# A change to a kernel

A Trainium2 kernel in raw Bass. Each change is traced through the code before it is run; then its result is given, and at the end why.

## The inputs

From the reference program:

~~~python
kernel_name = 'mk_adaln_d4_jaxref_r8_522ac5'
~~~

The reference program's inputs, by name, type and shape:

~~~text
L0_attn_x: float32 [16, 256, 128]
L0_attn_W_in: float32 [128, 512]
L0_attn_b_in: float32 [512]
L0_attn_conv_k: float32 [4, 1, 256]
L0_attn_conv_b: float32 [256]
L0_attn_A_log: float32 [256, 16]
L0_attn_W_xp: float32 [256, 48]
L0_attn_b_xp: float32 [48]
L0_attn_W_dt: float32 [16, 256]
L0_attn_b_dt: float32 [256]
L0_attn_D_ssm: float32 [256]
L0_attn_W_out: float32 [256, 128]
L0_attn_b_out: float32 [128]
L0_ffn_w_gate: float32 [352, 128]
L0_ffn_w_up: float32 [352, 128]
L0_ffn_w_down: float32 [128, 352]
L0_c: float32 [16, 128]
L0_wmod: float32 [128, 768]
L1_attn_Wq: float32 [128, 128]
L1_attn_bq: float32 [128]
L1_attn_Wk: float32 [128, 128]
L1_attn_bk: float32 [128]
L1_attn_Wv: float32 [128, 128]
L1_attn_bv: float32 [128]
L1_attn_Wo: float32 [128, 128]
L1_attn_bo: float32 [128]
L1_attn_lq1: float32 [16, 8]
L1_attn_lk1: float32 [16, 8]
L1_attn_lq2: float32 [16, 8]
L1_attn_lk2: float32 [16, 8]
L1_attn_gn_w: float32 [16, 8]
L1_attn_gn_b: float32 [16, 8]
L1_ffn_Wqkv: float32 [6, 128, 3072]
L1_ffn_q_scale: float32 [6, 64]
L1_ffn_k_scale: float32 [6, 64]
L1_ffn_Wo: float32 [6, 1024, 128]
L1_ffn_ln_g: float32 [6, 128]
L1_ffn_ln_b: float32 [6, 128]
L1_ffn_W1: float32 [6, 128, 682]
L1_ffn_b1: float32 [6, 682]
L1_ffn_W2: float32 [6, 341, 128]
L1_ffn_b2: float32 [6, 128]
L1_c: float32 [16, 128]
L1_wmod: float32 [128, 768]
L2_attn_Wq: float32 [128, 128]
L2_attn_bq: float32 [128]
L2_attn_Wk: float32 [128, 32]
L2_attn_bk: float32 [32]
L2_attn_Wv: float32 [128, 32]
L2_attn_bv: float32 [32]
L2_attn_Wo: float32 [128, 128]
L2_attn_bo: float32 [128]
L2_ffn_router_w: float32 [128, 8]
L2_ffn_router_b: float32 [8]
L2_ffn_routed_w1: float32 [8, 128, 64]
L2_ffn_routed_w3: float32 [8, 128, 64]
L2_ffn_routed_w2: float32 [8, 64, 128]
L2_ffn_shared_w1: float32 [2, 128, 64]
L2_ffn_shared_w3: float32 [2, 128, 64]
L2_ffn_shared_w2: float32 [2, 64, 128]
L2_c: float32 [16, 128]
L2_wmod: float32 [128, 768]
L3_attn_w_q: float32 [1024, 128]
L3_attn_w_k: float32 [1024, 128]
L3_attn_w_v: float32 [1024, 128]
L3_attn_w_o: float32 [128, 1024]
L3_ffn_w1: float32 [512, 128]
L3_ffn_b1: float32 [512]
L3_ffn_w2: float32 [128, 512]
L3_ffn_b2: float32 [128]
L3_c: float32 [16, 128]
L3_wmod: float32 [128, 768]
~~~

## The kernel

This version passes the check below. Parts that the changes do not touch are left out, as marked.

~~~python
import itertools
from contextlib import ExitStack
import numpy as np
import concourse.bass as bass
from concourse import mybir
P = 128
ALU = mybir.AluOpType
ACT = mybir.ActivationFunctionType
AX = mybir.AxisListType
F32 = mybir.dt.float32
BF16 = mybir.dt.bfloat16
I32 = mybir.dt.int32
# ... lines 13 to 32 left out
def open_core(nc, ctx, x_in):
    core = Core()
    core.nc, core.ctx = nc, ctx
    core.B, core.S, core.D = x_in.shape
    def sb(name, shape, dt=F32):
        return ctx.enter_context(nc.sbuf_tensor(name, shape, dt))
    core.x = sb("x", [P, core.B, core.S])
    core.mod = sb("mod", [P, LAYERS, 6, core.B])
    core.ident = sb("ident", [P, P])
    core.mean_w = sb("mean_w", [P, P])
    core.center_w = sb("center_w", [P, P])
    core.eps = sb("eps", [P, 1])
    return core
def stage_load(core, T):
    nc, B, S = core.nc, core.B, core.S
    TT = B * S // P
    with ExitStack() as ctx:
        sg = Signals(nc, ctx, "ld")
        def sb(name, shape, dt=F32):
            return ctx.enter_context(nc.sbuf_tensor(name, shape, dt))
# ... lines 53 to 67 left out
        def _(sp):
            sp.dma_start(xin[:, :, :], T["L0_attn_x"].rearrange("b (t p) d -> p (b t) d", p=P)).then_inc(sg["x_in"], 16)
            for l in range(LAYERS):
                sp.dma_start(wmod[:, l, :], T[f"L{l}_wmod"]).then_inc(sg["w_in"], 16)
        @block.scalar
        def _(act):
            for l in range(LAYERS):
                with nc.allow_non_contiguous_dma("small"):
                    act.dma_start(cT[:, l, :], T[f"L{l}_c"].rearrange("b d -> d b")).then_inc(sg["c_in"], 16)
# ... lines 77 to 79 left out
        def _(pool):
            pool.memset(core.ident[:, :], 0.0).then_inc(sg["zero"], 1)
# ... lines 82 to 84 left out
            pool.affine_select(out=core.ident[:, :], in_=core.ident[:, :], compare_op=ALU.not_equal, fill=1.0,
                               base=0, pattern=[[-1, P]], channel_multiplier=1).then_inc(sg["ident"], 1)
            pool.wait_ge(sg["ident"], 1)
            pool.wait_ge(sg["const"], 2)
            pool.tensor_tensor(core.center_w[:, :], core.ident[:, :], core.mean_w[:, :], ALU.subtract).then_inc(sg["const"], 1)
        @block.tensor
        def _(pe):
            pe.wait_ge(sg["ident"], 1)
            pe.wait_ge(sg["x_in"], 16)
            for g in range(groups):
                if g >= 2:
                    pe.wait_ge(sg["x_copied"], g - 1)
                for t in range(4):
                    last = pe.transpose(ps_x[:, g % 2, t, :], xin[:, 4 * g + t, :], core.ident[:, :])
# ... lines 99 to 135 left out
def stage_store(core, out):
    nc, B, S = core.nc, core.B, core.S
    TT = B * S // P
    groups = TT // 4
    with ExitStack() as ctx:
        sg = Signals(nc, ctx, "st")
# ... lines 142 to 147 left out
        def _(pe):
            for g in range(groups):
                if g >= 2:
                    pe.wait_ge(sg["x_copied"], g - 1)
                for t in range(4):
                    c = 4 * g + t
                    last = pe.transpose(ps_x[:, g % 2, t, :], x_flat[:, c * P:(c + 1) * P], core.ident[:, :])
# ... lines 155 to 166 left out
def wait(eng, sem, value):
    if not isinstance(value, int) or value > 0:
        eng.wait_ge(sem, value)
def engine_loop(eng, start, end):
    return eng.bass.Fori(start, end, engines=bass.OrderedEngineSet([eng.engine]), hint_back_edge=True)
def pairs(eng, count, body):
# ... lines 173 to 175 left out
    if count > 2:
        with engine_loop(eng, 1, count // 2) as i:
            body(2 * i, 0)
            body(2 * i + 1, 1)
class AdaNorm:
    def __init__(self, core, ctx, sg, layer, shift, scale, buffers=None):
        nc = core.nc
        self.core, self.sg, self.layer, self.shift, self.scale = core, sg, layer, shift, scale
        self.items = core.B // 2
        W = self.W = 2 * core.S
        self.h = ctx.enter_context(nc.sbuf_tensor(f"h{layer}{shift}", [P, core.B, core.S], F32))
        self.sq, self.rstd = buffers or [ctx.enter_context(nc.sbuf_tensor(f"{name}{layer}{shift}", [P, depth, W], F32))
                                         for name, depth in (("sq", 2), ("rstd", 4))]
        with ExitStack() as passing:
            self.cen = passing.enter_context(nc.psum_tensor(f"cen{layer}{shift}", [P, 4, W], F32))
            self.var = passing.enter_context(nc.psum_tensor(f"var{layer}{shift}", [P, 2, W], F32))
# ... lines 192 to 194 left out
        sg, core = self.sg, self.core
# ... lines 196 to 207 left out
        nc, sg, core = self.core.nc, self.sg, self.core
# ... lines 209 to 223 left out
    def dve(self, dve, between=lambda n: None):
        nc, sg, core = self.core.nc, self.sg, self.core
        between(0)
        for m in range(self.items):
# ... lines 228 to 232 left out
            for b in (2 * m, 2 * m + 1):
                last = nc.vector.tensor_scalar(self.h[:, b, :], self.h[:, b, :], core.mod[:, self.layer, self.scale, b:b + 1],
                                               core.mod[:, self.layer, self.shift, b:b + 1], ALU.mult, ALU.add)
            last.then_inc(sg["h"], 1)
def add_residual(core, sg, dve, n, tmp, b, layer, gate):
    xb = core.x[:, bass.ds(b, 1), :].rearrange("p b s -> p (b s)")
    return core.nc.vector.scalar_tensor_tensor(out=xb, in0=tmp, scalar=core.mod[:, layer, gate, bass.ds(b, 1)],
                                               in1=xb, op0=ALU.mult, op1=ALU.add)
def items_loop(eng, count, body):
    body(0, 0)
    if count > 1:
        with engine_loop(eng, 1, count) as n:
            body(n, None)
class SmallHeads:
    H, DH = 16, 8
    def __init__(self, core, ctx, sg, name, causal, v_cols):
        nc, S = core.nc, core.S
        self.core, self.sg, self.causal, self.v_cols = core, sg, causal, v_cols
        def sb(n, shape, dt=F32):
            return ctx.enter_context(nc.sbuf_tensor(f"{name}_{n}", shape, dt))
# ... lines 253 to 264 left out
        if causal:
            self.identb = sb("identb", [P, P], BF16)
            self.maskf = sb("maskf", [P, P])
            self.mask = sb("mask", [P, P], BF16)
# ... lines 269 to 274 left out
    def pool_consts(self, pool):
        sg, nc = self.sg, self.core.nc
# ... lines 277 to 281 left out
        pool.tensor_copy(self.mask[:, :], self.maskf[:, :]).then_inc(sg["mask"], 1)
        pool.tensor_copy(self.identb[:, :], self.core.ident[:, :]).then_inc(sg["mask"], 1)
    def pe(self, pe, n, j):
        sg, H = self.sg, self.H
        def scores(h):
            g, r = h // 4, 32 * (h % 4)
            wait(pe, sg["exp"], H * n + h - 2)
            for qt in range(2):
                ks = self.keys(qt)
                last = pe.matmul(self.ps_s[:, h % 3, qt, 0:ks], self.q[r:r + 8, j, g, qt * P:(qt + 1) * P],
                                 self.k[r:r + 8, j, g, 0:ks], start=True, stop=not self.causal, tile_position=(r, 0))
                if self.causal:
                    last = pe.matmul(self.ps_s[:, h % 3, qt, ks - P:ks], self.identb[:, :], self.mask[:, :],
                                     start=False, stop=True)
            last.then_inc(sg["scores"], 1)
        def turn(h):
            pe.wait_ge(sg["exp"], H * n + h + 1)
            wait(pe, sg["probT"], H * n + h - 1)
            for qt, kt in self.blocks:
                last = pe.transpose(self.ps_t[:, h % 2, kt, qt * P:(qt + 1) * P],
                                    self.prob[:, h % 3, qt, kt * P:(kt + 1) * P], self.core.ident[:, :])
# ... lines 303 to 321 left out
        nc, sg, H = self.core.nc, self.sg, self.H
# ... lines 323 to 345 left out
        nc, sg, H = self.core.nc, self.sg, self.H
# ... lines 347 to 356 left out
    def dve_out(self, dve, n, j, recip, out):
        nc, sg, H = self.core.nc, self.sg, self.H
# ... lines 359 to 363 left out
        for qt in range(2):
            last = nc.vector.tensor_tensor(out[:, qt, :, :], self.ps_o[:, qt, :, :],
                                           recip[:, :, qt:qt + 1].to_broadcast([P, H, self.DH]), ALU.mult)
        last.then_inc(sg["heads_out"], 1)
def shape_constants(T):
    f32 = np.float32
    out = {}
    S, DH, H = T["L0_attn_x"].shape[1], 8, 16
    freq = np.exp(-(np.arange(0, DH, 2, dtype=f32) / f32(DH)) * np.log(f32(10000.0)))
    angle = (np.arange(S, dtype=f32)[:, None] * freq).astype(f32).astype(np.float64)
    rope = np.zeros((P, 3, S), f32)
    for r in range(4):
        for d in range(DH):
# ... lines 377 to 379 left out
            for to in (d, DH + d):
                rope[32 * r + to, 1], rope[32 * r + to, 2] = cos, sin
        rope[32 * r + 2 * DH, 1] = 1.0
    out["L2_rope"] = rope
    def spread(w, swap, group):
        to = np.zeros(w.shape[:-1] + (4, P), w.dtype)
        for h in range(H):
            src = (h // 4 if group else h) * DH
            for d in range(DH):
                to[..., h // 4, 32 * (h % 4) + d] = w[..., src + (d ^ 1 if swap else d)]
        return to
# ... lines 391 to 394 left out
    same = lambda v: twice(v, v)
    out["L2_w_k"] = np.stack([same(spread(wk, s == 1, True)) for s in range(2)], 1)
    b = np.stack([same(spread(bk, s == 1, True)).T for s in range(2)], 1)
# ... lines 398 to 401 left out
    out["L2_w13"] = np.stack([np.concatenate([pair(T[f"L2_ffn_routed_w{k}"]), pair(T[f"L2_ffn_shared_w{k}"])], 1)
                              for k in (1, 3)], 1)
    rows = lambda w: w.reshape(2, w.shape[0] // 2, -1, P).transpose(1, 0, 2, 3).reshape(-1, P, P)
    w2 = np.concatenate([rows(T["L2_ffn_routed_w2"]), rows(T["L2_ffn_shared_w2"])], 0)
# ... lines 406 to 409 left out
    out["L0_cols"] = np.stack([by_tile(T["L0_attn_" + k]) for k in ("conv_b", "b_dt", "D_ssm")]).transpose(2, 0, 1).copy()
    N2 = 2 * T["L0_attn_A_log"].shape[1]
    out["mamba_sel"] = np.repeat(np.eye(N2, dtype=f32)[:, :, None], P, axis=2)
    DIM, WIN = 64, 32
# ... lines 414 to 418 left out
    zoom = base[None] ** ((tok - S // 2) / (WIN // 2)).astype(np.float64)[:, None]
    rope = np.zeros((S, 2, 2, DIM), np.float64)
    for a, m in enumerate((8.0 * zoom, 1.0 / zoom)):
        c, s = np.cos(ang) * m, np.sin(ang) * m
        rope[:, a, 0] = np.concatenate([c, c], 1)
        rope[:, a, 1] = np.concatenate([-s, s], 1)
    out["L1_rope"] = np.ascontiguousarray((2.0 ** LIFT * rope).reshape(2, P, 2, 2, DIM).transpose(1, 0, 2, 3, 4)).astype(f32)
    i, c = (np.arange(P) % WIN)[:, None], np.arange(2 * WIN)[None]
# ... lines 427 to 433 stand in the diff
    wv = T["L1_ffn_Wqkv"][:, :, 2 * H * DIM:]
    out["L1_wvT"] = np.ascontiguousarray(wv.reshape(wv.shape[0], P, H // 2, P).transpose(0, 3, 2, 1).reshape(wv.shape[0], P, -1))
    FF = T["L1_ffn_W2"].shape[1]
    FT = (FF + P - 1) // P
    LL = qs.shape[0]
# ... lines 439 to 441 left out
    out["L1_vecs"] = np.concatenate([np.stack([T["L1_ffn_ln_g"], T["L1_ffn_ln_b"], T["L1_ffn_b2"]], 2),
                                     tiles(T["L1_ffn_b1"][:, :FF]), tiles(T["L1_ffn_b1"][:, FF:])], 2)
    out["L3_w_oT"] = np.ascontiguousarray(T["L3_attn_w_o"].T)
    w = np.zeros((P, 2, 4, P), f32)
    b = np.zeros((P, 2, 4), f32)
# ... lines 447 to 451 left out
    out["L1_cols"] = np.stack([T["L1_attn_bo"], T["L1_attn_gn_w"].reshape(-1), T["L1_attn_gn_b"].reshape(-1)], 1)
    lvec = np.zeros((P, 4, 4, DH), f32)
# ... lines 454 to 459 left out
def stage_binary_ffn(core, T):
    nc, B, S = core.nc, core.B, core.S
# ... lines 462 to 464 left out
    with ExitStack() as ctx:
        sg = Signals(nc, ctx, "bf")
        def sb(name, shape, dt=F32):
            return ctx.enter_context(nc.sbuf_tensor("bf_" + name, shape, dt))
# ... lines 469 to 492 left out
        def _(pe):
            pe.wait_ge(sg["w_bin"], 1)
            for k in range(2):
                for t in range(HT):
                    last = pe.transpose(ps_w[:, k, t, :], raw[:, k, t, :], core.ident[:, :])
# ... lines 498 to 560 left out
class Quantizer:
    STEPS = 11
    def __init__(self, core, sb, sg, name, blocks):
        self.nc, self.sg, self.name = core.nc, sg, name
# ... lines 565 to 572 left out
        nc, sg, name = self.nc, self.sg, self.name
# ... lines 574 to 577 left out
    def pool(self, pool, n):
        sg, name = self.sg, self.name
        pool.wait_ge(sg[name + "_sign"], n + 1)
        pool.wait_ge(sg[name + "_half"], n + 1)
        pool.tensor_tensor(self.sign[:, :, :], self.sign[:, :, :], self.half[:, :, :].to_broadcast([P, self.blocks, 16]),
                           ALU.mult).then_inc(sg[name + "_signed"], 1)
    def dve(self, dve, n, src, dst, read=0):
        nc, sg, name, shape = self.nc, self.sg, self.name, [P, self.blocks, 16]
# ... lines 586 to 598 left out
        done(nc.vector.tensor_tensor(self.mag[:, :, :], self.mag[:, :, :], self.amax[:, :, :].to_broadcast(shape), ALU.mult))
# ... lines 600 to 620 left out
def stage_fp4_ffn(core, T):
    nc, B, S = core.nc, core.B, core.S
    I = T["L0_ffn_w_gate"].shape[0]
# ... lines 624 to 627 left out
    with ExitStack() as ctx:
        sg = Signals(nc, ctx, "fp")
        def sb(name, shape, dt=F32):
            return ctx.enter_context(nc.sbuf_tensor("fp_" + name, shape, dt))
# ... lines 632 to 667 left out
        def run(eng, first, item):
            first()
            pairs(eng, B - 2, item)
            item(B - 2, 0, nxt=1)
            item(B - 1, 1, nxt=0)
        def fresh(n):
            return isinstance(n, int) and n == 0
        @block.gpsimd
        def _(pool):
# ... lines 677 to 682 left out
            def first():
# ... lines 684 to 694 left out
            run(pool, first, item)
        @block.tensor
        def _(pe):
            def turn_h(n, j):
                pe.wait_ge(sg["h_fixed"], n + 1)
                wait(pe, sg["h_tok"], n)
                for t in range(2):
                    last = pe.transpose(ps_a[:, t * P:(t + 1) * P], h_fixed[:, j, t * P:(t + 1) * P], core.ident[:, :])
                last.then_inc(sg["h_turned"], 1)
            def turn_weights():
                pe.wait_ge(sg["qw_done"], 1)
                m = 0
                for k in range(2):
                    for t in range(IT):
                        wait(pe, sg["wT"], m - 1)
                        src = wraw[:, (k * IT + t) * DB:(k * IT + t + 1) * DB, :].rearrange(flat)
                        pe.transpose((ps_t, ps_o)[m % 2][:, 0:P], src, core.ident[:, :]).then_inc(sg["w_turned"], 1)
                        m += 1
                for t in range(IT):
                    pe.wait_ge(sg["wT"], m - 1)
                    pe.transpose((ps_t, ps_o)[m % 2][0:rows[t], 0:P], down[:, t * P:t * P + rows[t]], core.ident[:, :]).then_inc(sg["w_turned"], 1)
                    m += 1
                pe.wait_ge(sg["wT"], m)
            def project(n):
                pe.wait_ge(sg["qx_done"], n + 1)
                wait(pe, sg["hqT"], n)
                for t in range(2):
                    last = pe.transpose(ps_b[:, t * P:(t + 1) * P], hq[:, t, :], core.ident[:, :])
# ... lines 723 to 730 left out
            def back(n):
                pe.wait_ge(sg["qh_done"], n + 1)
                for t in range(IT):
                    wait(pe, sg["hidT"], IT * n + t)
                    for k in range(2):
                        last = pe.transpose(ps_t[0:rows[t], k * P:(k + 1) * P], hidq[:, k, t * P:t * P + rows[t]], core.ident[:, :])
# ... lines 737 to 742 left out
            def first():
# ... lines 744 to 756 left out
            run(pe, first, item)
            back(B - 1)
        @block.scalar
        def _(act):
# ... lines 761 to 788 left out
            def first():
# ... lines 790 to 804 left out
            run(act, first, item)
            hidden_turned(B - 1)
        @block.vector
        def _(dve):
# ... lines 809 to 823 left out
            def first():
# ... lines 825 to 841 left out
            run(dve, first, item)
# ... lines 843 to 846 left out
def stage_gqa_attention(core, T):
    nc, B, S = core.nc, core.B, core.S
    H, DH, R, K, TOP = 16, 8, 4, 32, 16
    PAIRS, GROUPS = H // 2 * B, H // R * B
    ITEM = H // 2
    SLOTS = ITEM * (B + 4)
    with ExitStack() as ctx:
        sg = Signals(nc, ctx, "gq")
        def sb(name, shape, dt=F32):
            return ctx.enter_context(nc.sbuf_tensor("gq_" + name, shape, dt))
# ... lines 857 to 868 left out
        mask = sb("mask", [P, S])
# ... lines 870 to 890 left out
        def _(sp):
# ... lines 892 to 897 left out
            sp.dma_start(bv[:, :], T["L2_attn_bv"].rearrange("(a n) -> a n", a=1).to_broadcast([P, 32])).then_inc(sg["w_in"], 16)
# ... lines 899 to 902 left out
        def _(pool):
            pool.memset(v[:, :, :, :, :], 0.0).then_inc(sg["v_zero"], 1)
            pool.memset(mask[:, :], 0.0).then_inc(sg["mask_zero"], 1)
# ... lines 906 to 909 left out
            pool.affine_select(out=mask[:, P:2 * P], in_=mask[:, P:2 * P], compare_op=ALU.is_ge, fill=-1e30,
# ... lines 911 to 935 left out
        def _(pe):
# ... lines 937 to 960 left out
            def scores(p, side, qt):
# ... lines 962 to 971 left out
                last = pe.matmul(ps_s[:, side, qt, 0:keys], q[r:r + K, j, g, qt * P:(qt + 1) * P], k[r:r + K, j, g, 0:keys],
                                 start=True, stop=True, tile_position=(r, 0))
                if qt == 1:
                    last.then_inc(sg["scores"], 1)
            def scores_turned(p, side, kt):
# ... lines 977 to 984 left out
                to = ps_st[:, side, 2 * P * kt:2 * P + P * kt]
                last = pe.matmul(to, k[r:r + K, j, g, kt * P:(kt + 1) * P], q[r:r + K, j, g, kt * P:S],
                                 start=True, stop=True, tile_position=(r, 0))
                if kt == 1:
                    last.then_inc(sg["scores_turned"], 1)
            def turn_max(G):
# ... lines 991 to 993 left out
                for t in range(2):
                    last = pe.transpose(ps_x[:, 0, t * P:(t + 1) * P], nmax[:, G % 2, t, :], core.ident[:, :])
                last.then_inc(sg["max_turned"], 1)
            def weigh(G):
# ... lines 998 to 1002 left out
                for kt in range(2):
                    for r in range(R):
                        last = pe.matmul(ps_o[32 * r:32 * r + 32, 0, kt * P:S], v[:, n % 2, kt, g, :],
                                         prob[:, G % 2, r, 2 * P * kt:2 * P + P * kt],
                                         start=(kt == 0), stop=(kt == 1), tile_position=(0, 32 * r))
                last.then_inc(sg["weighed"], 1)
            def turn_out(G):
# ... lines 1010 to 1013 left out
                for t in range(2):
                    last = pe.transpose(ps_x[:, 1, t * P:(t + 1) * P], o_sb[:, G % 2, t * P:(t + 1) * P], core.ident[:, :])
                last.then_inc(sg["o_turned"], 1)
            def turn_item(n):
                pe.wait_ge(sg["o_tok"], 4 * (n + 1))
                pe.wait_ge(sg["v_in"], min(n + 3, B))
                for t in range(2):
                    last = pe.transpose(ps_i[:, 0, t * P:(t + 1) * P], o_tok[:, n % 2, t, :], core.ident[:, :])
# ... lines 1022 to 1025 left out
            for slot in range(SLOTS):
# ... lines 1027 to 1044 left out
                first, second = due(slot, 3, 1, PAIRS), due(slot, 8, 1, PAIRS)
                for half in range(2):
                    for side in range(2):
                        if first is not None:
                            scores(first, side, half)
# ... lines 1050 to 1100 left out
        def _(dve):
# ... lines 1102 to 1121 left out
            def maxima(p):
# ... lines 1123 to 1128 left out
                for side in range(2):
                    c = 32 * (2 * (p % 2) + side) + TOP
                    for qt in range(2):
                        last = nc.vector.tensor_tensor_reduce(
                            out=masked[:, side, qt, P * (1 - qt):S], in0=ps_s[:, side, qt, 0:P * (qt + 1)], in1=mask[:, P * (1 - qt):S],
# ... lines 1134 to 1139 left out
            def normalise(G):
# ... lines 1141 to 1147 left out
                for t in range(2):
                    last = nc.vector.tensor_tensor(o_tok[:, n % 2, t, 32 * g:32 * g + 32].rearrange("p (r d) -> p r d", r=R),
                                                   turned[:, t, :, 0:DH],
                                                   recip[:, G % 2, t, :].rearrange("p (r a) -> p r a", a=1).to_broadcast([P, R, DH]), ALU.mult)
# ... lines 1152 to 1169 left out
def stage_diff_attention(core, T):
    nc, B, S = core.nc, core.B, core.S
    H, DH, R, K = 16, 8, 4, 32
    PAIRS, GROUPS = H // 2 * B, H // R * B
    ITEM = H // 2
    SLOTS = ITEM * (B + 4)
    with ExitStack() as ctx:
        sg = Signals(nc, ctx, "df")
        def sb(name, shape, dt=F32):
            return ctx.enter_context(nc.sbuf_tensor("df_" + name, shape, dt))
# ... lines 1180 to 1215 left out
        def _(sp):
# ... lines 1217 to 1220 left out
            sp.dma_start(bv[:, :], T["L1_attn_bv"].rearrange("(a n) -> a n", a=1).to_broadcast([P, P])).then_inc(sg["w_in"], 16)
# ... lines 1222 to 1231 left out
        def _(pe):
# ... lines 1233 to 1251 left out
            def scores(p, side, qt):
# ... lines 1253 to 1261 left out
                last = pe.matmul(ps_s[:, side, qt, :], q[r:r + K, j, g, qt * P:(qt + 1) * P], k[r:r + K, j, g, :],
                                 start=True, stop=True, tile_position=(r, 0))
                if qt == 1:
                    last.then_inc(sg["scores"], 1)
            def scores_turned(p, side, kt):
# ... lines 1267 to 1274 left out
                last = pe.matmul(ps_st[:, side, kt, :], k[r:r + K, j, g, kt * P:(kt + 1) * P], q[r:r + K, j, g, :],
                                 start=True, stop=True, tile_position=(r, 0))
                if kt == 1:
                    last.then_inc(sg["scores_turned"], 1)
            def turn_max(G):
# ... lines 1280 to 1282 left out
                for t in range(2):
                    last = pe.transpose(ps_x[:, 0, t * P:(t + 1) * P], nmax[:, G % 2, t, :], core.ident[:, :])
                last.then_inc(sg["max_turned"], 1)
            def weigh(G):
# ... lines 1287 to 1291 left out
                for kt in range(2):
                    for r in range(R):
                        last = pe.matmul(ps_o[32 * r:32 * r + 32, 0, :], v[:, n % 2, kt, R * g + r, :], prob[:, G % 2, r, kt, :],
                                         start=(kt == 0), stop=(kt == 1), tile_position=(0, 32 * r))
                last.then_inc(sg["weighed"], 1)
            def turn_out(G):
# ... lines 1298 to 1301 left out
                for t in range(2):
                    last = pe.transpose(ps_x[:, 1, t * P:(t + 1) * P], o_sb[:, G % 2, t * P:(t + 1) * P], core.ident[:, :])
                last.then_inc(sg["o_turned"], 1)
            def turn_item(n):
                pe.wait_ge(sg["o_tok"], 4 * (n + 1))
                pe.wait_ge(sg["v_in"], min(n + 3, B))
                for t in range(2):
                    last = pe.transpose(ps_i[:, 0, t * P:(t + 1) * P], o_tok[:, n % 2, t, :], core.ident[:, :])
# ... lines 1310 to 1320 left out
            for slot in range(SLOTS):
# ... lines 1322 to 1340 left out
                first, second = due(slot, 3, 1, PAIRS), due(slot, 8, 1, PAIRS)
                for half in range(2):
                    for side in range(2):
                        if first is not None:
                            scores(first, side, half)
# ... lines 1346 to 1413 left out
        def _(dve):
# ... lines 1415 to 1457 left out
            def normalise(G):
# ... lines 1459 to 1465 left out
                for t in range(2):
                    last = nc.vector.tensor_tensor(o_tok[:, n % 2, t, 32 * g:32 * g + 32].rearrange("p (r d) -> p r d", r=R),
                                                   turned[:, t, :, 0:DH],
                                                   recip[:, G % 2, t, :].rearrange("p (r a) -> p r a", a=1).to_broadcast([P, R, DH]), ALU.mult)
# ... lines 1470 to 1504 left out
def stage_causal_attention(core, T):
    nc, B, S = core.nc, core.B, core.S
    OT = T["L3_attn_w_q"].shape[0] // P
    INV = float(OT * P) ** -0.5
    with ExitStack() as ctx:
        sg = Signals(nc, ctx, "ca")
        def sb(name, shape, dt=F32):
            return ctx.enter_context(nc.sbuf_tensor("ca_" + name, shape, dt))
# ... lines 1513 to 1518 left out
        mask = sb("mask", [P, 3, P])
# ... lines 1520 to 1533 left out
        def run(eng, step):
            for k in range(4):
                step(k, k % 2)
            with engine_loop(eng, 2, B // 2) as i:
# ... lines 1538 to 1541 left out
        def live(n):
            return not isinstance(n, int) or 0 <= n < B
# ... lines 1544 to 1549 left out
        def _(pool):
            pool.memset(mask[:, :, :], 0.0).then_inc(sg["mask0"], 1)
            pool.wait_ge(sg["mask0"], 1)
            for m in (0, 2):
                pool.affine_select(out=mask[:, m, :], in_=mask[:, m, :], compare_op=ALU.is_ge, fill=-1e30,
                                   base=0, pattern=[[-1, P]], channel_multiplier=1).then_inc(sg["mask"], 1)
# ... lines 1556 to 1562 left out
        def _(pe):
# ... lines 1564 to 1575 left out
            def scores(n, j):
                pe.wait_ge(sg["q"], n + 1)
                for t in range(2):
                    last = pe.transpose(ps_m[:, j, 0, t * P:(t + 1) * P], h_fixed[:, j, t * P:(t + 1) * P], core.ident[:, :])
# ... lines 1580 to 1584 left out
            def turn(n, j):
                pe.wait_ge(sg["normed"], n + 1)
                wait(pe, sg["probT"], n - 1)
                for m in range(3):
                    last = pe.transpose(ps_t[:, j, m, :], prob[:, j, m, :], core.ident[:, :])
# ... lines 1590 to 1649 left out
        def _(dve):
# ... lines 1651 to 1654 left out
            dve.wait_ge(sg["mask"], 2)
            def maxima(n, j):
                dve.wait_ge(sg["scores"], n + 1)
                wait(dve, sg["turned"], n - 1)
                nc.vector.scalar_tensor_tensor(out=prob[:, j, :, :].rearrange("p a b -> p (a b)"),
                                               in0=ps_s[:, j, 0:3, :].rearrange("p a b -> p (a b)"), scalar=INV,
                                               in1=mask[:, :, :].rearrange("p a b -> p (a b)"), op0=ALU.mult,
# ... lines 1662 to 1686 left out
def stage_local_transformer(core, T):
    nc, B, S = core.nc, core.B, core.S
    L = T["L1_ffn_Wqkv"].shape[0]
    INNER = T["L1_ffn_Wqkv"].shape[2] // 3
    DH, WIN = 64, 32
# ... lines 1692 to 1694 left out
    WINDOWS = S // WIN
    frows = [min(P, FF - t * P) for t in range(FT)]
    with ExitStack() as ctx:
        sg = Signals(nc, ctx, "lt")
        def sb(name, shape, dt=F32):
            return ctx.enter_context(nc.sbuf_tensor("lt_" + name, shape, dt))
        def psum(name, shape, dt=F32):
            return ctx.enter_context(nc.psum_tensor("lt_" + name, shape, dt))
        z = sb("z", [P, 2, WINDOWS, 8, WIN])
# ... lines 1704 to 1714 left out
        b_out = sb("b_out", [P, 1])
        b_up = sb("b_up", [P, 2, FT])
        least = sb("least", [P, 2])
        scales = sb("scales", [P, 2, 2, DH])
        rope = sb("rope", [P, 2, 2, 2, DH])
# ... lines 1720 to 1726 stand in the diff
        norm = sb("norm", [P, 4, H])
        log = sb("log", [P, 4, H])
        rnorm = sb("rnorm", [P, 4, H, 1])
        rot = sb("rot", [P, 2, H, DH])
        qk = sb("qk", [P, 4, H, DH])
        qT = sb("qT", [P, H // 2, S])
        kT = sb("kT", [P, H // 2, WIN + S])
        nmax = sb("nmax", [P, 2, H, 1])
        prob = sb("prob", [P, 2, H, 2 * WIN])
# ... lines 1736 to 1762 left out
        def run(eng, body, next_layer):
            def layer(l, last):
                with engine_loop(eng, 0, B // 2 - 1) as i:
                    body(Item(l, 2 * i, 0), Item(l, 2 * i + 1, 1))
                    body(Item(l, 2 * i + 1, 1), Item(l, 2 * i + 2, 0))
                body(Item(l, B - 2, 0), Item(l, B - 1, 1), True)
                if last:
                    body(Item(l, B - 1, 1), None)
# ... lines 1771 to 1779 stand in the diff
            sp.dma_start(maskf[:, :, 0, :], T["L1_mask"]).then_inc(sg["c_in"], 16)
            def tokens(b, j):
                xb = xs[:, j, :]
                sp.dma_start(xb[0:64, WIN:], y[0:64, bass.ds(b, 1), :].rearrange("p b s -> p (b s)")).then_inc(sg[f"xs{j}"], 16)
                sp.dma_start(xb[64:P, WIN + 1:], y[64:P, bass.ds(b, 1), 0:S - 1].rearrange("p b s -> p (b s)")).then_inc(sg[f"xs{j}"], 16)
# ... lines 1785 to 1790 left out
            def front_weights(l):
# ... lines 1792 to 1794 left out
                sp.dma_start(scales[:, :, :, :].rearrange("p a b d -> p (a b d)"),
                             T["L1_scales"][one, :].to_broadcast([P, 4 * DH])).then_inc(sg["front_in"], 16)
# ... lines 1797 to 1801 left out
                one = bass.ds(l, 1)
                sp.dma_start(w_2[:, :, :].rearrange("p a n -> p (a n)"), T["L1_w2"][one, :, :].rearrange("l p n -> p (l n)")).then_inc(sg["back_in"], 16)
            def body(back, front, layer_ends=False):
                if front is None:
                    return
# ... lines 1807 to 1813 stand in the diff
                    sp.sem_inc(sg["fetch_step"], 1)
                    tokens(0, 0)
                    sp.wait_ge(sg["qk_proj"], 4 * (front.n + 1))
                    sp.sem_inc(sg["fetch_step"], 1)
                    sp.wait_ge(sg["table"], front.l + 1)
# ... lines 1819 to 1828 left out
                    sp.sem_inc(sg["fetch_step"], 1)
                    tokens(front.b + 1, 1 - front.j)
                other_halves(front)
            def next_layer(l, back, front):
                if back is None:
# ... lines 1834 to 1840 stand in the diff
                    back_weights(0)
                    tokens(1, 1)
                    other_halves(front)
                else:
                    sp.wait_ge(sg["x_turned"], front.n)
# ... lines 1846 to 1854 left out
        @block.gpsimd
        def _(pool):
            pool.memset(xs[:, :, :], 0.0).then_inc(sg["zeros"], 1)
            pool.memset(xs2[:, :], 0.0).then_inc(sg["zeros"], 1)
# ... lines 1859 to 1866 stand in the diff
                pool.sem_inc(sg[name], AHEAD * each)
            def rotated(m, u):
                pool.wait_ge(sg["qk_read"], 4 * m.n + u + 1)
                pool.tensor_tensor(qk[:, u, :, :], qk[:, u, :, :], rot[:, u % 2, :, :], ALU.add).then_inc(sg["added"], 1)
            def unit_length(m, u):
                pool.wait_ge(sg["added"], 4 * m.n + u + 1)
                pool.wait_ge(sg["rnorm"], 4 * m.n + u + 1)
                pool.tensor_tensor(qk[:, u, :, :], qk[:, u, :, :], rnorm[:, u, :, :].to_broadcast([P, H, DH]),
                                   ALU.mult).then_inc(sg["qk"], 1)
            def normalize(m, t):
                pool.wait_ge(sg["recip"], 2 * m.n + t + 1)
                pool.tensor_tensor(prob[:, t, :, :], prob[:, t, :, :], total[:, t, :, :].to_broadcast([P, H, 2 * WIN]),
# ... lines 1879 to 1893 left out
        @block.tensor
        def _(pe):
            for name, each in (("qk_proj", 4), ("z_made", 8), ("p_turned", 2), ("attn_out", 1), ("qk_turned", 4), ("f_centered", 1),
                               ("scores", 16), ("f_sumsq", 1), ("f_up", 2), ("x_turned", 1), ("f_down", 1)):
# ... lines 1898 to 1904 stand in the diff
                    pe.wait_ge(sg[f"xs{m.j}"], m.xs_ready)
                    pe.wait_ge(sg["ffn_h"], m.n - 1)
                elif u == 1:
                    pe.wait_ge(sg["y_ffn"], B + m.n - 1)
                c = WIN + P * t
# ... lines 1910 to 1913 left out
            def turn_qk(m, u, to):
                pe.wait_ge(sg["qk"], 4 * m.n + u + 1)
                for g in range(H // 2):
                    last = pe.transpose(to[:, P * g:P * g + P], qk[:, u, 2 * g:2 * g + 2, :].rearrange("p a b -> p (a b)"), core.ident[:, :])
                last.then_inc(sg["qk_turned"], 1)
# ... lines 1919 to 1926 stand in the diff
                            r, c = 64 * k, P * t + WIN * w
                            last = pe.matmul(to[WIN * w:WIN * w + WIN, 512 * k + 64 * g:512 * k + 64 * g + 64],
                                             qT[r:r + 64, g, c:c + WIN], kT[r:r + 64, g, c:c + 2 * WIN],
                                             start=False, stop=(g == H // 2 - 1), skip_group_check=True, tile_position=(r, WIN * w))
                            if g == H // 2 - 1:
                                last.then_inc(sg["scores"], 1)
            def turn_x(m, to):
                for i, w in enumerate(EARLY):
                    last = pe.transpose(to[:, P * i:P * i + P], xs[:, m.j, WIN * w:WIN * w + P], core.ident[:, :])
                last.then_inc(sg["x_turned"], 1)
            def turn_p(m, t, to):
                pe.wait_ge(sg["prob"], 2 * m.n + t + 1)
                for i in range(H // 2):
                    last = pe.transpose(to[:, P * i:P * i + P], prob[:, t, 2 * i:2 * i + 2, :].rearrange("p a c -> p (a c)"), core.ident[:, :])
                last.then_inc(sg["p_turned"], 1)
            def weigh(m, i, to):
                t, pair = i // 2, i % 2
                for w in (2 * pair, 2 * pair + 1):
                    for k in range(2):
                        r, c = 64 * k, 512 * k + 256 * (w % 2)
                        copy, i_w = window(4 * t + w, k)
                        last = pe.matmul(to[:, c:c + 256], xw[r:r + 64, copy, i_w, :],
                                         probT[r:r + 64, t, :, WIN * w:WIN * w + WIN], start=True, stop=True, tile_position=(r, 0))
# ... lines 1950 to 1964 left out
            def up(n, k, to):
                for t in range(FT):
                    c = FF * (1 - k) + P * t
                    last = pe.matmul(to[0:frows[t], S * t:S * t + S], w_1[:, c:c + frows[t]], xn[:, :], start=True, stop=True)
# ... lines 1969 to 2043 left out
            def next_layer(l, back, front):
# ... lines 2045 to 2049 left out
                for g in range(H // 2):
                    for k in range(2):
                        r = 64 * k
                        last = pe.matmul((X1, X3)[k][:, P * g:P * g + P], wvT[r:r + 64, g, :], wo[r:r + 64, g, :], start=True, stop=True,
                                         tile_position=(r, 0))
# ... lines 2055 to 2063 left out
                pe.wait_ge(sg["folded"], 2 * (l + 1))
            run(pe, body, next_layer)
        @block.scalar
        def _(act):
            for name, each in (("square", 4), ("floor", 4), ("rnorm", 4), ("ln_norm", 4), ("qkT", 4), ("exp", 2), ("pT", 2), ("xw", 1), ("z", 4),
# ... lines 2069 to 2075 stand in the diff
                nc.scalar.activation(sq[:, u % 2, :], AT[u], ACT.Square).then_inc(sg["square"], 1)
            def inverse_norm(m, u):
                act.wait_ge(sg["sumsq"], 4 * m.n + u + 1)
                act.wait_ge(sg["rnorm"], 4 * m.n + u - 3)
                nc.scalar.activation(log[:, u, :], norm[:, u, :], ACT.Relu, bias=least[:, 0:1]).then_inc(sg["floor"], 1)
# ... lines 2081 to 2085 left out
            def turned_qk(m, u, src):
# ... lines 2087 to 2089 left out
                dst = kT[:, :, WIN + P * t:WIN + P * t + P] if a else qT[:, :, P * t:P * t + P]
# ... lines 2091 to 2178 left out
        def _(dve):
# ... lines 2180 to 2185 left out
            def rotate(m, u):
# ... lines 2187 to 2191 left out
                nc.vector.tensor_tensor(qk[:, u, :, :], src, table[:, t, a, 0, :, :].to_broadcast([P, H, DH]), ALU.mult)
                dve.wait_ge(sg["added"], 4 * m.n + u - 1)
                for k in range(2):
                    last = nc.vector.tensor_tensor(rot[:, u % 2, :, HD * k:HD * k + HD], src[:, :, HD * (1 - k):HD * (1 - k) + HD],
                                                   table[:, t, a, 1, :, HD * k:HD * k + HD].to_broadcast([P, H, HD]), ALU.mult)
# ... lines 2197 to 2201 left out
            def softmax(m, t, src):
# ... lines 2203 to 2207 left out
                nc.vector.tensor_tensor(prob[:, t, :, :], s, nmax[:, t, :, :].to_broadcast([P, H, 2 * WIN]), ALU.subtract).then_inc(sg["s_read"], 1)
# ... lines 2209 to 2287 left out
            dve.wait_ge(sg["y_ffn"], 2 * B + AHEAD + B * (L - 1))
            for b in range(B):
                add_residual(core, sg, dve, b, y[:, b, :], b, 1, GATE_B)
def stage_mamba(core, T):
    nc, B, S = core.nc, core.B, core.S
# ... lines 2293 to 2298 left out
    ROW_C, ROW_DT = 32, 64
    assert CT == 2 and N <= ROW_C and R <= ROW_C
    with ExitStack() as ctx:
        sg = Signals(nc, ctx, "mb")
        def sb(name, shape, dt=F32):
            return ctx.enter_context(nc.sbuf_tensor("mb_" + name, shape, dt))
# ... lines 2305 to 2318 left out
        one = sb("one", [P, 1])
# ... lines 2320 to 2339 left out
        halves = decay[:, :, :, :, :].rearrange("p j t k s -> p j t (k s)")
# ... lines 2341 to 2344 left out
        def run(eng, ahead, here, phase, back):
            def item(n, j, more=True):
                first = isinstance(n, int) and n == 0
                for g in range(G):
# ... lines 2349 to 2353 left out
                    if not first:
# ... lines 2355 to 2360 left out
            pairs(eng, B - 2, item)
# ... lines 2362 to 2366 left out
        def _(sp):
# ... lines 2368 to 2388 left out
            def phase(n, j, g):
                if g == 4:
                    sp.wait_ge(sg["bcd"], n + 1)
                    sp.sem_inc(sg["rows_step"], 1)
                    if not (isinstance(n, int) and n == 0):
# ... lines 2394 to 2397 left out
                    for name, low, high in (("b_soon", 0, SOON), ("b_late", SOON, N)):
                        sp.dma_start(bs[:, j, 0, low:high, :].rearrange("p n s -> p (n s)"),
                                     rows[j:j + 1, S * low:S * high].to_broadcast([P, S * (high - low)])).then_inc(sg[name], 16)
            run(sp, idle, idle, phase, idle)
        @block.gpsimd
        def _(pool):
# ... lines 2404 to 2408 left out
            for t in range(CT):
                for k in range(TAPS):
                    pool.tensor_tensor(taps[:, k, t, :], core.ident[:, :], kern[:, k, t:t + 1].to_broadcast([P, P]), ALU.mult)
                last = pool.tensor_tensor(skip[:, t, :], core.ident[:, :], cols[:, 2, t:t + 1].to_broadcast([P, P]), ALU.mult)
            last.then_inc(sg["diagonals"], 1)
            def ahead(n, j, g):
# ... lines 2415 to 2419 left out
                pool.tensor_tensor(drive[:, g % 2, :, :, :], u[:, j, :, :, :].to_broadcast([P, CT, 2, S]),
                                   bs[:, j, :, 2 * g:2 * g + 2, :].to_broadcast([P, CT, 2, S]), ALU.mult).then_inc(sg["drive"], 1)
# ... lines 2422 to 2431 left out
        def _(pe):
# ... lines 2433 to 2437 left out
            def spread(n, j, g):
# ... lines 2439 to 2441 left out
                for k in range(2):
                    last = pe.matmul(ps_n[:, 0, k, :], sel[ROW_C:, 2 * g + k, :], bcd[ROW_C:ROW_C + N, j, :], start=True, stop=True,
                                     tile_position=(ROW_C, 0))
                last.then_inc(sg["c_spread"], 1)
            def summed(n, j, g):
# ... lines 2447 to 2449 left out
                for k in range(2):
                    last = pe.matmul(ps_y[:, :], core.ident[:, :], read[:, g % 2, :, k, :], start=(g == 0 and k == 0),
# ... lines 2452 to 2456 left out
            def here(n, j, g):
# ... lines 2458 to 2460 left out
                elif not (isinstance(n, int) and n == 0):
                    summed(n - 1, 1 - j, G - 1)
            def phase(n, j, g):
# ... lines 2464 to 2488 left out
                if g == 4:
                    pe.wait_ge(sg["bcd"], n + 1)
                    for t in range(CT):
                        last = pe.matmul(ps_a[:, t, :], w_dt[ROW_DT:, t, :], bcd[ROW_DT:, j, :], start=True, stop=True,
                                         tile_position=(ROW_DT, 0))
                    last.then_inc(sg["dt_proj"], 1)
            def back(n, j, g):
                if isinstance(n, int) and n == B - 1 and g == 0:
                    summed(n, j, G - 1)
                if g == 1:
                    pe.wait_ge(sg["y_gated"], n + 1)
                    pe.wait_ge(sg["bcd"], n + 1 if isinstance(n, int) and n == B - 1 else n + 2)
# ... lines 2501 to 2564 left out
        def _(dve):
# ... lines 2566 to 2571 left out
            def here(n, j, g):
# ... lines 2573 to 2582 left out
                nc.vector.tensor_tensor(read[:, g % 2, :, :, :], state[:, g % 2, :, :, :],
                                        ps_n[:, :, :, :].to_broadcast([P, CT, 2, S]), ALU.mult).then_inc(sg["read"], 1)
# ... lines 2585 to 2609 left out
def stage_moe(core, T):
    nc, B, S = core.nc, core.B, core.S
    E = T["L2_ffn_router_w"].shape[1]
    PAIRS = E // 2 + 1
# ... lines 2614 to 2616 left out
    with ExitStack() as ctx:
        sg = Signals(nc, ctx, "mo")
        def sb(name, shape, dt=F32):
            return ctx.enter_context(nc.sbuf_tensor("mo_" + name, shape, dt))
# ... lines 2621 to 2656 left out
        def _(sp):
            sp.dma_start(wr[:, :], T["L2_ffn_router_w"]).then_inc(sg["w_in"], 16)
            sp.dma_start(br[:, 0, :], T["L2_ffn_router_b"].rearrange("(a n) -> a n", a=1).to_broadcast([P, E])).then_inc(sg["w_in"], 16)
# ... lines 2660 to 2662 left out
            for i in range(items):
# ... lines 2664 to 2668 left out
                for k in range(2):
                    sp.dma_start(gate_b[64 * k:64 * k + 64, i % 3, :, :].rearrange("p e w -> p (e w)"),
                                 rows[i:i + 1, k * GATED * W:(k + 1) * GATED * W].to_broadcast([64, GATED * W])).then_inc(sg[f"gates{i % 3}"], 16)
        @block.tensor
        def _(pe):
# ... lines 2674 to 2686 left out
            def turn(i):
# ... lines 2688 to 2691 left out
                for t in range(W // P):
                    last = pe.transpose(ps_r[0:E, i % 2, t * P:(t + 1) * P], gate[:, i // EACH, (i % EACH) * (W // P) + t, :], core.ident[:, :])
# ... lines 2694 to 2753 left out
        def _(dve):
            ln.dve(dve)
            dve.wait_ge(sg["w_in"], 16 * LOADS)
            def maxima(g):
                dve.wait_ge(sg["logits"], g + 1)
                ps = ps_r[:, g % 2, 0:TT * E].rearrange("p (t e) -> p t e", e=E)
                nc.vector.tensor_tensor(logit[:, g, :, :], ps, br[:, :, :].to_broadcast([P, TT, E]), ALU.add).then_inc(sg["logit_read"], 1)
# ... lines 2761 to 2763 left out
                nc.vector.tensor_tensor(gate[:, g, :, :], logit[:, g, :, :], top[:, g, 0, :, :].to_broadcast([P, TT, E]),
                                        ALU.subtract).then_inc(sg["shifted"], 1)
            def choose(g):
# ... lines 2767 to 2775 left out
                for k, src in enumerate((logit, rest)):
# ... lines 2777 to 2779 left out
                    after(done(nc.vector.tensor_tensor(cand[:, g, :, :], src[:, g, :, :], top[:, g, k, :, :].to_broadcast([P, TT, E]), ALU.is_equal)))
# ... lines 2781 to 2801 left out
                nc.vector.tensor_tensor(gate[:, g, :, :], gate[:, g, :, :], gsum[:, g, :, :].to_broadcast([P, TT, E]), ALU.mult).then_inc(sg["gate"], 1)
# ... lines 2803 to 2834 left out
        core = open_core(nc, ctx, T["L0_attn_x"])
# ... lines 2836 to 2853 left out
~~~

## The check

Each version is built for the chip and then run in the instruction-level simulator with its race detector on. The run must end, and the outputs must be finite and agree with the reference within bounds. A version can fail by a data race, a semaphore race, a deadlock, NaN or inf, wrong values, a read of memory that it has not written, or a refusal by the build. The simulator fills memory that was never written with NaN and refuses most reads of bytes that still belong to an earlier tile.

## Change 1, to the kernel above

~~~diff
--- before.py
+++ after.py
@@ -427,7 +427,8 @@
     seen = (c >= i) & (c <= i + WIN)
     mask = np.where(seen, 0.0, -1e30).astype(f32)
     start = np.where(seen & ~((np.arange(P)[:, None] < WIN) & (c < WIN)), 0.0, -1e30).astype(f32)
-    out["L1_mask"] = np.stack([start, mask], 1)
+    halves = [start[WIN:2 * WIN], start[0:WIN]] * 2, [mask[WIN:2 * WIN], mask[0:WIN]] * 2
+    out["L1_mask"] = np.stack([np.concatenate(h, 0) for h in halves], 1)
     qs, ks = T["L1_ffn_q_scale"], T["L1_ffn_k_scale"]
     swap = lambda v: np.concatenate([v[:, DIM // 2:], v[:, :DIM // 2]], 1)
     out["L1_scales"] = np.concatenate([qs, swap(qs), ks, swap(ks)], 1)
@@ -1720,7 +1721,7 @@
         table = sb("table", [P, 2, 2, 2, 1, DH])
         maskf = sb("maskf", [P, 2, 1, 2 * WIN])
         mask = sb("mask", [P, 2, H // 2, 2 * WIN], BF16)
-        identb = sb("identb", [P, P], BF16)
+        place = sb("place", [P, P], BF16)
         xs = sb("xs", [P, 2, WIN + S])
         xw = sb("xw", [P, 2, WINDOWS // 2, P])
         sq = sb("sq", [P, 2, INNER])
@@ -1771,9 +1772,8 @@
                 else:
                     next_layer(l + 1, Item(l, B - 1, 1), Item(l + 1, 0, 0))
             next_layer(0, None, Item(0, 0, 0))
-            with engine_loop(eng, 0, L - 1) as l:
-                layer(l, False)
-            layer(L - 1, True)
+            for l in range(L):
+                layer(l, l == L - 1)
         @block.sync
         def _(sp):
             sp.dma_start(rope[:, :, :, :, :], T["L1_rope"]).then_inc(sg["c_in"], 16)
@@ -1807,7 +1807,7 @@
                 sp.wait_ge(sg["x_turned"], front.n)
                 sp.sem_inc(sg["fetch_step"], 1)
                 if layer_ends:
-                    if isinstance(front.l, int):
+                    if front.l == L - 1:
                         other_halves(front)
                         return
                     sp.wait_ge(sg["y_ffn"], front.n + 2)
@@ -1834,7 +1834,7 @@
                     sp.sem_inc(sg["xs0"], 32)
                     sp.sem_inc(sg["xs1"], 32)
                     sp.sem_inc(sg["xw_moved"], 32 * AHEAD)
-                    sp.wait_ge(sg["zeros"], 8)
+                    sp.wait_ge(sg["zeros"], 12)
                     sp.wait_ge(sg["h"], B // 2)
                     tokens(0, 0)
                     front_weights(0)
@@ -1859,8 +1859,16 @@
             pool.memset(least[:, 0:1], -LEAST).then_inc(sg["zeros"], 1)
             pool.memset(least[:, 1:2], LEAST * 4.0 ** LIFT).then_inc(sg["zeros"], 1)
             pool.memset(kT[:, :, :], 0.0).then_inc(sg["zeros"], 1)
+            pool.memset(place[:, :], 0.0).then_inc(sg["zeros"], 1)
             pool.wait_ge(sg["c_in"], 32)
-            pool.tensor_copy(identb[:, :], core.ident[:, :]).then_inc(sg["zeros"], 1)
+            pool.wait_ge(sg["zeros"], 6)
+            def ident_at(r):
+                return core.ident[r:r + WIN, r:r + WIN].rearrange("p (w i) -> p w i", w=1)
+            for r in range(0, P, WIN):
+                first, last = (0, 1) if r % 64 else (1, 4)
+                pool.tensor_copy(place[r:r + WIN, WIN * first:WIN * last].rearrange("p (w i) -> p w i", i=WIN),
+                                 ident_at(r).to_broadcast([WIN, last - first, WIN])).then_inc(sg["zeros"], 1)
+            pool.wait_ge(sg["zeros"], 10)
             for t in range(2):
                 pool.tensor_copy(mask[:, t, :, :], maskf[:, t, :, :].to_broadcast([P, H // 2, 2 * WIN])).then_inc(sg["zeros"], 1)
             for name, each in (("added", 4), ("qk", 4), ("prob", 2)):
@@ -1898,7 +1906,7 @@
                 pe.sem_inc(sg[name], AHEAD * each)
             ln.pe(pe)
             pe.wait_ge(sg["ln_normed"], B // 2)
-            pe.wait_ge(sg["zeros"], 8)
+            pe.wait_ge(sg["zeros"], 12)
             def project(m, u):
                 a, t = UNITS[u]
                 if u == 0:
@@ -1919,8 +1927,9 @@
             def scores(m, t, to):
                 pe.wait_ge(sg["qkT"], 4 * m.n + 2 * t + 2)
                 for k in range(2):
-                    pe.matmul(to[:, 512 * k:512 * k + 512], identb[:, :], mask[:, t, :, :].rearrange("p h c -> p (h c)"),
-                              start=True, stop=False, skip_group_check=True)
+                    r = 64 * k
+                    pe.matmul(to[:, 512 * k:512 * k + 512], place[r:r + 64, :], mask[r:r + 64, t, :, :].rearrange("p h c -> p (h c)"),
+                              start=True, stop=False, skip_group_check=True, tile_position=(r, 0))
                 for g in range(H // 2):
                     for w in range(4):
                         for k in range(2):
@@ -2069,7 +2078,7 @@
                                ("f_square", 1), ("f_log", 1), ("f_var", 1), ("gelu", 1)):
                 act.sem_inc(sg[name], AHEAD * each)
             ln.act(act)
-            act.wait_ge(sg["zeros"], 8)
+            act.wait_ge(sg["zeros"], 12)
             def square(m, u):
                 act.wait_ge(sg["qk_proj"], 4 * m.n + u + 1)
                 act.wait_ge(sg["sumsq"], 4 * m.n + u - 1)
~~~

### Trace

1. The hunks, in order.
   - `shape_constants`: `L1_mask` is rebuilt from the first two 32-row blocks of `start` and `mask`.
   - SBUF: `identb` becomes `place`, `[P, P]` BF16.
   - `run`: the device loop over layers becomes a Python loop; `l` is always an int.
   - SP `body`: the last-layer test changes from `isinstance(front.l, int)` to `front.l == L - 1`.
   - SP, PE, ACT: the wait on `zeros` goes from 8 to 12.
   - Pool: `place` is cleared, then filled by four copies, with waits at 6 and 10 on `zeros`.
   - PE `scores`: the mask matmul contracts 64 rows at `tile_position=(r, 0)`.

2. The constant. `halves = [..] * 2, [..] * 2` parses as a tuple of two four-element lists. Each concatenation has 4 × 32 = 128 rows of 64 float32 columns, and `np.stack(..., 1)` gives `[128, 2, 64]`, the shape that `maskf[:, :, 0, :]` receives. Rows 0-31 and 64-95 hold `start[32:64]`; rows 32-63 and 96-127 hold `start[0:32]`. In `start`, the extra exclusion applies only where `np.arange(P)[:, None] < WIN`, and `i` is taken modulo 32. Blocks 32-63, 64-95 and 96-127 of the old table were therefore equal, so two blocks carry everything.

3. `place`. For r=0, `r % 64` is 0, so (first, last) = (1, 4): rows 0-31 receive the identity at columns 32-63, 64-95 and 96-127. For r=32 the pair is (0, 1): rows 32-63 receive it at columns 0-31. r=64 repeats the first case on rows 64-95, and r=96 the second on rows 96-127.
   Does each output partition get exactly one mask row? In rows 0-63, column i below 32 has a one at row 32+i, which holds `start[i]`. Column 32w+i for w of 1 to 3 has a one at row i, which holds `start[32+i]`. Rows 64-127 give the same pattern. For `t=1` both blocks come from `mask`, whose rows repeat every 32. The product equals the old identity times the old mask, and the other terms are 0 times a finite -1e30. No NaN arises there, because the memset fills the rest of `place`.

4. Shapes of the copies. `ident_at(r)` is `[32, 1, 32]`, broadcast to `[32, 3, 32]` or `[32, 1, 32]`. The destinations are 96 or 32 columns rearranged with `i=WIN`, giving the same shapes. Input and output start on the same partition r. The diagonal block `core.ident[r:r+32, r:r+32]` is an identity of 32. Both operands are in SBUF, so Pool may touch them; fp32 to BF16 was also the old copy's conversion.

5. `zeros`, counted. Before: `xs`, `xs2`, two `least`, `kT` make 5, `identb` 6, two mask copies 8, matching the old constant. Now: the five, `place` 6, four copies 10, two masks 12.
   Can the Pool wait at 6 be met by anything else? Only six increments have been issued in front of it, so all six must have completed. It thus covers the memset of `place` before the copies overwrite parts of it, which matters because the Trainium skill's GPSIMD page says consecutive Pool instructions are no barrier between cores. The wait at 10 likewise needs all four copies, and 12 on PE needs the total. Nothing later in the printed Pool lines increments `zeros`.

6. Readers of the new bytes. `pe.wait_ge(sg["zeros"], 12)` stands ahead of every `scores` call, so `place` and `mask` are complete when read. The mask copies still follow `pool.wait_ge(sg["c_in"], 32)`, which needs both the rope and the mask loads. Whether DVE waits on `zeros` lies in left-out lines. The DVE lines printed read neither `place` nor `mask`, so nothing printed makes that a fault.

7. The matmul. Stationary `place[r:r + 64, :]` is 64 × 128 BF16; moving `mask[r:r + 64, t, :, :]` is 64 × 512, since 8 × 64 = 512. Output is 512 fp32, one bank. Both operands start at partition r = 0 or 64, agreeing with `tile_position=(r, 0)`, and the output starts at partition 0. `weigh` already uses 64 rows at r with 128 output partitions in the same position, so the form is in use.

8. Do two row tiles now meet in one bank? The k=0 mask matmul uses rows 0-63 and writes columns 0-511, bank 0 of the pair; k=1 uses rows 64-127 and writes the other bank. The following scores use `r = 64 * k` and write `512 * k + 64 * g`, so row tile k only ever writes bank k. The skill's PSUM page forbids different row tiles in one bank at the same time; this split avoids that inside `scores`, and matmuls on one tile land in issue order.
   Each mask matmul has `start=True` over all 128 partitions and all 512 columns, so every quadrant's bits are set. The scores with `start=False` then add onto the mask; the start in bank 1 cannot clear bank 0.

9. Earlier contents of `to`. The only printed wait in `scores` is `qkT` at `4 * m.n + 2 * t + 2`; the callers choosing `to` are left out. Reuse of a bank whose former contents another engine reads must wait for that read, and that read follows completion of the writes. The printed lines give no breach.

10. The layer loop. Previously l = 0..L-2 ran as a register and L-1 as an int. Now the same L values run in the same order, with `last` true for L-1 only. `layer` still uses `if last`, so `next_layer(l + 1, ...)` is called for all others.
    At SP, `layer_ends` comes with `front = Item(l, B - 1, 1)`. The old int test was true only for L-1. The new comparison returns there only for L-1; for l=0 with L above 1 it proceeds to the `y_ffn` wait and the rest. Had the old test stayed, every layer would return early; the hunk closes that.
    Integer `l` in slices is legal: `bass.ds(l, 1)` already received ints through `back_weights(0)` and the first `next_layer`. Semaphore values depend on n computed from the same l and b, so the totals are unaltered. Other `isinstance` tests on layers may sit in left-out lines; none is printed.

11. Names and space. `place` takes the same 256 bytes per partition as `identb` did in this stage. The other `identb` belongs to `SmallHeads` under its own attribute. The printed uses of the local name are all replaced.

12. Weighing. The riskiest new access is the pair of half-array mask matmuls into the two score banks; `r = 64 * k` in both the mask and score matmuls keeps one row tile per bank. The overwrite of `place` is closed by `pool.wait_ge(sg["zeros"], 6)`, and the layer test by `front.l == L - 1`. Residual doubt rests on unseen waits and unseen int tests. The forecast is a pass.

Verdict before the run: it passes the check (chance of passing: 83 in 100).

### Result

The version passed the check. It also gave the right result on a Trainium2 chip.

## Why change 1 passed

A near version failed with a data race:

~~~text
RaceCondition: Serialization hazard (Pool instruction with Q7 core 0 reading SBUF partitions 32-47 then Pool instruction with Q7 core 2 reading SBUF partitions 32-47): the earlier instruction is Pool instruction #229 and engine Pool is only synchronized with Pool instructions through #227 when the current instruction issues; two Q7 cores both reading, or both writing, the same 16 SBUF partitions at the same time can corrupt data and hang the Pool engine (seen on trn2 hardware). Make the Pool engine wait for the earlier instruction's completion before it issues the current one.
Earlier instruction:
[cut]
~~~

From that version to this one:

~~~diff
--- before.py
+++ after.py
@@ -1869,4 +1869,5 @@
                 pool.tensor_copy(place[r:r + WIN, WIN * first:WIN * last].rearrange("p (w i) -> p w i", i=WIN),
                                  ident_at(r).to_broadcast([WIN, last - first, WIN])).then_inc(sg["zeros"], 1)
+            pool.wait_ge(sg["zeros"], 10)
             for t in range(2):
                 pool.tensor_copy(mask[:, t, :, :], maskf[:, t, :, :].to_broadcast([P, H // 2, 2 * WIN])).then_inc(sg["zeros"], 1)
~~~

The easy place to break is the Pool queue, where copies with different start partitions now stand next to full-height ones. The settled rule is that a Pool instruction's Q7 cores are counted from its operand's start partition.

The copy for r=32 starts at partition 32, so its core 0 reads `core.ident` on partitions 32-47. A mask copy starts at 0, so its core 2 reads `maskf` on partitions 32-47. The bytes differ, but the message says that two cores reading the same 16 partitions at once can corrupt data and hang the engine.

The Trainium skill's GPSIMD page says that consecutive Pool instructions are no barrier between cores. `pool.wait_ge(sg["zeros"], 10)` supplies the order: 6 memsets and 4 placement copies must complete before the first mask copy issues.

The near version differs by that one line, and its run stopped on core 0 against core 2 on partitions 32-47. The pair is likely the r=32 copy and the first mask copy; the message as printed names no source line.

On the other side, `pool.wait_ge(sg["zeros"], 6)` keeps the full-height memsets apart from the copies at 32, 64 and 96. The four copies themselves cover separate blocks of 32 partitions. The chip result printed for this version was right.

The trace in hindsight. Step 5 decided the ordering: 5 + 1 + 4 + 2 = 12, with 10 reached only after all four copies. It reached the right line but not its purpose: "likewise needs all four copies" gives no hazard between those copies and the mask copies, and the change of core mapping with the start partition is missing. Step 12 placed the main risk in the row tiles, which the near run does not touch.

Steps 6, 9 and 10 leaned on left-out lines: DVE's waits, the choice of `to`, and unseen int tests. The check and the chip run raised no fault from any of them.

To carry over. When full-height Pool instructions are split into ones starting at other partitions, check each Pool pair, not only neighbouring ones, for different Q7 cores both reading, or both writing, the same 16 partitions, even where the tensors differ, and look for a completion wait or an explicit drain between them.
